# A change to a kernel

A Trainium2 kernel in Tile for eight cores. Each change is traced through the code before it is run; then its result is given, and at the end why.

## The inputs

From the reference program:

~~~python
kernel_name = 'mk_flamingo_gated_d1_seqx_r4_4ac406'
~~~

The reference program's inputs, by name, type and shape, before any split over the cores:

~~~text
x: bfloat16 [128, 128, 256]
ctx_1024: bfloat16 [128, 128, 256]
fside_Bx16xSxS2_0: bfloat16 [128, 16, 128, 128]
g_xattn: bfloat16 [1]
g_ffn: bfloat16 [1]
L0_xattn_Wq: bfloat16 [256, 256]
L0_xattn_bq: bfloat16 [256]
L0_xattn_Aq: bfloat16 [8, 256]
L0_xattn_Bq: bfloat16 [256, 8]
L0_xattn_Wk: bfloat16 [256, 256]
L0_xattn_bk: bfloat16 [256]
L0_xattn_Ak: bfloat16 [8, 256]
L0_xattn_Bk: bfloat16 [256, 8]
L0_xattn_Wv: bfloat16 [256, 256]
L0_xattn_bv: bfloat16 [256]
L0_xattn_Av: bfloat16 [8, 256]
L0_xattn_Bv: bfloat16 [256, 8]
L0_ffn_Wg: bfloat16 [256, 8]
L0_ffn_bg: bfloat16 [8]
L0_ffn_W1: bfloat16 [8, 256, 256]
L0_ffn_b1: bfloat16 [8, 256]
L0_ffn_W2: bfloat16 [8, 256, 256]
L0_ffn_b2: bfloat16 [8, 256]
~~~

## The kernel

This version passes the check below. Lines that stand in the diff are not repeated here, as marked.

~~~python
from concourse import bass, mybir, masks
from concourse.libnrt import ArmIdentity
from concourse.kernels.custom_comms.operand import get_peer_info
from contextlib import ExitStack
F32, BF16, I32, U32 = mybir.dt.float32, mybir.dt.bfloat16, mybir.dt.int32, mybir.dt.uint32
ALU = mybir.AluOpType
ACTF = mybir.ActivationFunctionType
AX = mybir.AxisListType
ET = mybir.EngineType
NB = 16
GA, GB = 8, 6
GC = NB - GA - GB
EPS = 1e-5
BIG = 1e30
LO, HI = 1e-25, 1e25
SLOT = list(range(GA)) + [GA + GC + i for i in range(GB)] + [GA + i for i in range(GC)]
NF = 16
def input_shard_spec():
    return {}
def _chip_cores(n):
    return {ArmIdentity(k, n=n).logical: ArmIdentity(k, n=n).pa for k in range(n)}
def kernel(tc, ins, outs):
    nc = tc.nc
    ins = {k: v[tuple(slice(None) for _ in v.shape)] for k, v in ins.items()}
    x, ctx, bias = ins["x"], ins["ctx_1024"], ins["fside_Bx16xSxS2_0"]
    out = outs[0]
    cores = _chip_cores(128)
    with ExitStack() as st:
# ... lines 29 to 35 stand in the diff
        sm = st.enter_context(tc.tile_pool(name="sm", bufs=2))
        psS = st.enter_context(tc.tile_pool(name="psS", bufs=1, space=bass.MemoryType.PSUM))
        psO = st.enter_context(tc.tile_pool(name="psO", bufs=1, space=bass.MemoryType.PSUM))
        psM = st.enter_context(tc.tile_pool(name="psM", bufs=3, space=bass.MemoryType.PSUM))
        dram = st.enter_context(tc.tile_pool(name="dram", bufs=1, space=bass.MemoryType.DRAM))
        x1 = acts.tile([128, NB, 256], F32, name="x1")
        rcpall = acts.tile([128, NB, 16], F32, name="rcpall")
        OW = NB * 256 + NF
        obuf = acts.tile([128, OW], BF16, name="obuf")
        recv = acts.tile([128, 7, OW], BF16, name="recv")
        def load_xc(b0, n, dyn=None):
# ... lines 47 to 53 stand in the diff
            bt = bpool.tile([128, 4, 512], BF16, name="bt")
            nc.sync.dma_start(out=bt[:], in_=bias[bass.ds(pid * NB + b, 1)].rearrange("o (r h) (q j) k -> (o h q) r (j k)", r=4, j=4))
            return bt
        wl = {}
        for i, n in enumerate("kqv"):
            a = recv[0:8, i, 512:768]
            nc.scalar.dma_start(out=a, in_=ins[f"L0_xattn_A{n}"][:, :])
            bb = recv[:, i, 1024:1040].rearrange("p (c r) -> p c r", c=2)
            nc.scalar.dma_start(out=bb, in_=ins[f"L0_xattn_B{n}"].rearrange("(c o) r -> o c r", c=2))
            w = recv[:, i, 0:512].rearrange("p (c h) -> p c h", c=2)
            nc.sync.dma_start(out=w, in_=ins[f"L0_xattn_W{n}"].rearrange("(c o) h -> o c h", c=2))
            wl[n] = (w, a, bb)
            if i == 0:
                xcs = {0: load_xc(0, 4)}
        bts = {b: load_bias(b) for b in range(3)}
        ident = const.tile([128, 128], BF16, name="ident")
        masks.make_identity(nc, ident[:])
        stage = const.tile([128, 128], BF16, name="stage")
        nc.vector.memset(stage[:], 0.0)
        for i, n in enumerate("qk"):
            nc.gpsimd.dma_start(out=stage[2 * i:2 * i + 2, :].rearrange("c (r j) -> c r j", r=4),
                                in_=ins[f"L0_xattn_b{n}"].rearrange("(r c j) -> c r j", r=4, c=2))
        nc.gpsimd.dma_start(out=stage[4:20, :], in_=ins["L0_ffn_b1"].rearrange("e (c p) -> (e c) p", c=2))
        def row(name, n, key):
            t = const.tile([128, n], BF16, name=name)
            nc.gpsimd.dma_start(out=t[:], in_=ins[key].flatten().rearrange("(o n) -> o n", o=1).broadcast_to((128, n)))
            return t
        g2 = const.tile([128, 2], BF16, name="g2")
        for i, k in enumerate(("g_xattn", "g_ffn")):
            nc.gpsimd.dma_start(out=g2[:, i:i + 1], in_=ins[k].flatten().rearrange("(o n) -> o n", o=1).broadcast_to((128, 1)))
        bvrow = row("bvrow", 256, "L0_xattn_bv")
        ones = const.tile([128, 128], BF16, name="ones")
        nc.gpsimd.memset(ones[:], 1.0)
        trif = const.tile([128, 128], BF16, name="trif")
        nc.gpsimd.affine_select(trif[:], ones[:], pattern=[[1, 128]], base=0, channel_multiplier=-1,
                                compare_op=ALU.is_gt, fill=0.0)
        pidx = const.tile([128, 1], I32, name="pidx")
        nc.gpsimd.iota(pidx[:], pattern=[[0, 1]], base=0, channel_multiplier=1)
        pmask = const.tile([128, 2], F32, name="pmask")
        nc.vector.tensor_scalar(pidx[:], pidx[:], 4, 1, ALU.logical_shift_right, ALU.bitwise_and)
        nc.vector.tensor_copy(pmask[:, 1:2], pidx[:])
        nc.vector.tensor_scalar(pmask[:, 0:1], pmask[:, 1:2], -1.0, 1.0, ALU.mult, ALU.add)
        tg = const.tile([128, 2], F32, name="tg")
        nc.scalar.activation(tg[:], g2[:], ACTF.Tanh)
        wT = {}
        for i, n in enumerate("kqv"):
            w, a, bb = wl[n]
            bT = recv[0:8, i, 768:1024]
            bps = psM.tile([8, 256], BF16, name="pm")
            for c in range(2):
                nc.tensor.transpose(bps[:, c * 128:(c + 1) * 128], bb[:, c, :], ident[:])
            nc.vector.tensor_scalar(bT, bps[:], 2.0, None, ALU.mult)
            wt = const.tile([128, 2, 256], BF16, name=f"wt{n}")
            for hc in range(2):
                ps = psM.tile([128, 256], F32, name="pm")
                for oc in range(2):
                    nc.tensor.matmul(ps[:, oc * 128:(oc + 1) * 128], lhsT=w[:, oc, hc * 128:(hc + 1) * 128], rhs=ident[:],
                                     start=oc == 0, stop=False, skip_group_check=True)
                nc.tensor.matmul(ps[:], lhsT=a[:, hc * 128:(hc + 1) * 128], rhs=bT, start=False, stop=True, skip_group_check=True)
                if n == "v":
                    nc.vector.tensor_scalar(wt[:, hc, :], ps[:], tg[:, 0:1], None, ALU.mult)
                else:
                    nc.vector.tensor_scalar(
                        wt[:, hc, :].rearrange("p (c r j) -> p c r j", c=2, r=4),
                        ps[:].rearrange("p (r c j) -> p c r j", r=4, c=2),
                        0.25 if n == "q" else 1.0, None, ALU.mult)
            wT[n] = wt
        bcols = const.tile([128, 20], F32, name="bcols")
        stp = psM.tile([128, 128], BF16, name="pm")
        nc.tensor.transpose(stp[:], stage[:], ident[:])
        nc.vector.tensor_copy(bcols[:], stp[:, 0:20])
        nc.vector.tensor_scalar(bcols[:, 0:2], bcols[:, 0:2], 0.25, None, ALU.mult)
        bcol = {"q": bcols[:, 0:2], "k": bcols[:, 2:4]}
        b1c = bcols[:, 4:20]
        bvt = const.tile([128, 256], F32, name="bvt")
        nc.vector.tensor_scalar(bvt[:], bvrow[:], tg[:, 0:1], None, ALU.mult)
        bgrow = row("bgrow", 8, "L0_ffn_bg")
        wg = const.tile([128, 2, 8], BF16, name="wg")
        nc.gpsimd.dma_start(out=wg[:], in_=ins["L0_ffn_Wg"].rearrange("(k p) e -> p k e", k=2))
        b2p = const.tile([128, 256], BF16, name="b2p")
        nc.vector.memset(b2p[:], 0.0)
        nc.gpsimd.dma_start(out=b2p[0:8, :], in_=ins["L0_ffn_b2"][:, :])
        b2t = const.tile([128, 2048], BF16, name="b2t")
        vaug = acts.tile([128, 8, 16, 17], BF16, name="vaug")
        nc.gpsimd.memset(vaug[:, :, :, 16:17], 1.0)
        w1 = const.tile([128, 8, 2, 256], BF16, name="w1")
        w2 = const.tile([128, 8, 2, 256], BF16, name="w2")
        ntA, ntB = GA + 7, GB + 7
        xsort = dram.tile([ntA * 128, 256], BF16, name="xsort")
        ysort = {"A": dram.tile([ntA * 128, 256], BF16, name="ysortA"), "B": dram.tile([ntB * 128, 256], BF16, name="ysortB")}
        zt = const.tile([128, 256], BF16, name="zt")
        nc.vector.memset(zt[:], 0.0)
        desc = const.tile([128, 8], F32, name="desc")
        for e in range(8):
            nc.vector.memset(desc[:, e:e + 1], float(8 - e))
        jt = const.tile([128, 16], F32, name="jt")
        ji = const.tile([128, 16], I32, name="ji")
        nc.gpsimd.iota(ji[:], pattern=[[128, 16]], base=0, channel_multiplier=0)
        nc.vector.tensor_copy(jt[:], ji[:])
        bsel = const.tile([128, 8, 128], BF16, name="bsel")
        nc.gpsimd.memset(bsel[:], BIG)
        nc.gpsimd.affine_select(bsel[:], bsel[:], pattern=[[-1, 8], [0, 128]], base=0, channel_multiplier=1,
                                compare_op=ALU.is_equal, fill=0.0)
        nc.vector.memset(obuf[:, NB * 256:OW], 0.0)
        nc.vector.memset(recv[:, :, NB * 256:OW], 0.0)
        def ob(b):
            return obuf[:, SLOT[b] * 256:SLOT[b] * 256 + 256]
        def rsqrt(v, n, tag):
            w = sm.tile([128, n], F32, name=f"rw{tag}")
            nc.vector.tensor_scalar(w[:], v, EPS, None, ALU.add)
            hw = sm.tile([128, n], F32, name=f"rh{tag}")
            nc.vector.tensor_scalar(hw[:], v, EPS, -0.5, ALU.add, ALU.mult)
            y = sm.tile([128, n], F32, name=f"ry{tag}")
            yi = sm.tile([128, n], I32, name=f"ri{tag}")
            nc.vector.tensor_scalar(yi[:], w[:].bitcast(I32), 1, None, ALU.logical_shift_right)
            nc.vector.tensor_scalar(y[:].bitcast(I32), yi[:], -1.0, float(0x5F3759DF), ALU.mult, ALU.add)
            t = sm.tile([128, n], F32, name=f"rt{tag}")
            for _ in range(3):
                nc.vector.tensor_tensor(t[:], y[:], y[:], ALU.mult)
                nc.vector.tensor_tensor(t[:], t[:], hw[:], ALU.mult)
                nc.vector.scalar_tensor_tensor(y[:], t[:], 1.5, y[:], ALU.add, ALU.mult)
            return y
        def layernorm(srcs, dst, tag):
            n = len(srcs)
            mv = sm.tile([128, n, 2], F32, name=f"mv{tag}{n}")
            for i, s in enumerate(srcs):
                s6 = sm.tile([128, 6], F32, name="s6")
                nc.vector.bn_stats(s6[:], s)
                nc.vector.bn_aggr(mv[:, i, :], s6[:])
            rs = rsqrt(mv[:, :, 1], n, f"{tag}{n}")
            for i, s in enumerate(srcs):
                nc.vector.tensor_scalar(dst[:, i, :], s, mv[:, i, 0:1], rs[:, i:i + 1], ALU.subtract, ALU.mult)
        def project(xc, n, va):
# ... lines 187 to 225 stand in the diff
            bt = bts[b]
            S = [psS.tile([128, 512], F32, name=f"S{r}") for r in range(4)]
            for c in range(2):
                for r in range(4):
                    nc.tensor.matmul(S[r][:, c * 256:(c + 1) * 256],
                                     lhsT=kT[c][32 * r:32 * r + 32, i * 128:(i + 1) * 128],
                                     rhs=qbd[c][32 * r:32 * r + 32, :, i * 128:(i + 1) * 128],
                                     start=c == 0, stop=False, skip_group_check=True)
            for r in range(4):
                sv = S[r][:].rearrange("k (p j) -> k p j", j=4)
                for j in range(4):
                    nc.tensor.matmul(sv[:, :, j], lhsT=bt[:, r, j * 128:(j + 1) * 128], rhs=ident[:],
                                     start=False, stop=j == 3, skip_group_check=True)
            P = ppool.tile([128, 4, 512], BF16, name="P")
            for r in range(4):
                nc.scalar.activation(P[:, r, :], S[r][:], ACTF.Exp)
            return P
        def pv(P, va, rcp, xin, x1out):
            O = psO.tile([128, 16, 17], F32, name="O")
            for h in range(16):
                nc.tensor.matmul(O[:, h, :], lhsT=P[:, h // 4, (h % 4) * 128:(h % 4 + 1) * 128], rhs=va[:, h, :],
                                 start=h == 0, stop=h == 15, skip_group_check=True)
            nc.vector.reciprocal(rcp, O[:, :, 16])
            on = sm.tile([128, 16, 16], F32, name="on")
            nc.vector.tensor_tensor(on[:], O[:, :, 0:16], rcp.unsqueeze(2).broadcast_to((128, 16, 16)), ALU.mult)
# ... lines 251 to 270 stand in the diff
            nc.vector.tensor_reduce(mx[:], lg, AX.X, ALU.max)
            eq = sm.tile([128, n, 8], F32, name=f"eq{n}")
            nc.vector.tensor_tensor(eq[:], lg, bl(mx[:]), ALU.is_equal)
            nc.vector.tensor_tensor(eq[:], eq[:], desc[:].unsqueeze(1).broadcast_to((128, n, 8)), ALU.mult)
            nc.vector.tensor_reduce(mx[:], eq[:], AX.X, ALU.max)
            nc.vector.tensor_tensor(oh, eq[:], bl(mx[:]), ALU.is_equal)
        def dispatch(g, lg, x2, nb):
            nt = nb + 7
            bc = lambda t: t.unsqueeze(1).broadcast_to((128, nb, 8))
            oh = sm.tile([128, nb, 8], BF16, name=f"oh{g}")
            onehot(lg[:], nb, oh[:])
            C = psM.tile([128, nb + 1, 8], F32, name="pm")
            nc.tensor.matmul(C[:, 0:nb, :], lhsT=trif[:], rhs=oh[:], start=True, stop=False, skip_group_check=True)
            for i in range(nb):
                nc.tensor.matmul(C[:, i + 1:nb + 1, :], lhsT=ones[:], rhs=oh[:, i:i + 1, :].broadcast_to((128, nb - i, 8)),
                                 start=False, stop=i == nb - 1, skip_group_check=True)
            cnt = sm.tile([128, 8], F32, name="cnt")
            ci = sm.tile([128, 8], I32, name="ci")
            nc.vector.tensor_scalar(ci[:], C[:, nb, :], 127.0, None, ALU.add)
            nc.vector.tensor_scalar(ci[:], ci[:], 7, 7, ALU.logical_shift_right, ALU.logical_shift_left)
            nc.vector.tensor_copy(cnt[:], ci[:])
            incl = sm.tile([128, 8], F32, name="incl")
            zero8 = sm.tile([128, 8], F32, name="zero8")
            nc.vector.memset(zero8[:], 0.0)
            nc.vector.tensor_tensor_scan(incl[:], cnt[:], zero8[:], 0.0, ALU.add, ALU.add)
            base = sm.tile([128, 8], F32, name="base")
            nc.vector.tensor_tensor(base[:], incl[:], cnt[:], ALU.subtract)
            ps_ = sm.tile([128, nb, 8], F32, name=f"ps_{g}")
            nc.vector.tensor_tensor(ps_[:], C[:, 0:nb, :], bc(base[:]), ALU.add)
            nc.vector.tensor_tensor(ps_[:], ps_[:], oh[:], ALU.mult)
            pos = sm.tile([128, nb], U32, name=f"pos{g}")
            posf = sm.tile([128, nb], F32, name=f"posf{g}")
            nc.vector.tensor_reduce(posf[:], ps_[:], AX.X, ALU.add)
            nc.vector.tensor_copy(pos[:], posf[:])
            tj = sm.tile([128, nt, 8], F32, name=f"tj{g}")
            nc.vector.tensor_tensor(tj[:], jt[:, 0:nt].unsqueeze(2).broadcast_to((128, nt, 8)),
                                    incl[:].unsqueeze(1).broadcast_to((128, nt, 8)), ALU.is_ge)
            tef = sm.tile([128, nt], F32, name=f"tef{g}")
            nc.vector.tensor_reduce(tef[:], tj[:], AX.X, ALU.add)
            te = sm.tile([128, nt], I32, name=f"te{g}")
            nc.vector.tensor_scalar(te[:], tef[:], 7.0, None, ALU.min)
            sc = []
            for i in range(nb):
                d = nc.gpsimd.indirect_dma_start(
                    out=xsort[:], out_offset=bass.IndirectOffsetOnAxis(ap=pos[:, i:i + 1], axis=0),
                    in_=x2[:, i, :], in_offset=None)
                for p in sc:
                    tc.declare_no_dep(d.ins, p.ins, reason="positions are unique")
                sc.append(d)
# ... lines 320 to 346 stand in the diff
                nc.gpsimd.indirect_dma_start(
                    out=yt[:], out_offset=None, in_=ysort[g][:],
                    in_offset=bass.IndirectOffsetOnAxis(ap=pos[:, i:i + 1], axis=0))
                eng.tensor_tensor(ob(b0 + i), x1[:, b0 + i, :], yt[:], ALU.add)
        ohp = const.tile([128, 2, 128], BF16, name="ohp")
        nc.vector.memset(ohp[:], 0.0)
        def dense(lg, x2T, n, x1s, outs_):
            N = n * 128
            onehot(lg, n, ohp[:, 0:n, 0:8])
            pt = psM.tile([128, N], BF16, name="pm")
            for i in range(n):
                nc.tensor.transpose(pt[:, i * 128:(i + 1) * 128], ohp[:, i, :], ident[:])
            ohT = sm.tile([128, 256], BF16, name="ohT", bufs=1)[:, 0:N]
            nc.vector.tensor_copy(ohT, pt[:])
            ohm = sm.tile([128, 256], BF16, name="ohm", bufs=1)[:, 0:N]
            nc.vector.tensor_scalar(ohm, pt[:], -1.0, None, ALU.add)
# ... lines 363 to 382 stand in the diff
        first = {"A": 0, "B": GA, "C": GA + GB}
# ... lines 384 to 401 stand in the diff
                    cc.wait_inc(sem, total, acquire=[recv[:]])
                    for r in range(8):
                        src = (obuf if r == 0 else recv[:, r - 1, :])[:, s0 * 256:s1 * 256]
                        b0 = r * NB + first[g]
                        nc.sync.dma_start(out=out[b0:b0 + s1 - s0].rearrange("b q c -> q b c"),
                                          in_=src.rearrange("p (b c) -> p b c", c=256))
        x2s = wk.tile([128, max(GA, GB), 256], BF16, name="x2s", bufs=1)
        x2g = {"A": x2s, "B": x2s,
               "C": wk.tile([128, GC, 256], BF16, name="x2C", bufs=1)}
        lgg = {"A": sm.tile([128, GA, 8], F32, name="lgA", bufs=1), "B": sm.tile([128, GB, 8], F32, name="lgB", bufs=1),
# ... lines 412 to 483 stand in the diff
            nc.vector.tensor_tensor(flb[:], fl[:], obuf[:, NB * 256:NB * 256 + 1], ALU.max)
            fp = psM.tile([128, 1], F32, name="pm")
# ... lines 486 to 499 stand in the diff
                    for c in range(2):
                        for par in range(2):
                            nc.tensor.matmul(S[:, 2 * c + par, :], lhsT=qbd[c][32 * r:32 * r + 32, par, :],
                                             rhs=kT[c][32 * r:32 * r + 32, :], start=c == 0 and par == 0, stop=c == 1 and par == 1,
                                             skip_group_check=True)
                    nc.vector.tensor_tensor(Sb[:, 4 * r:4 * r + 4, :], S[:], bn[:, 4 * r:4 * r + 4, :], ALU.add)
                m = sm.tile([128, 16], F32, name="fbm", bufs=1)
                nc.vector.tensor_reduce(m[:], Sb, AX.X, ALU.max)
                nc.vector.tensor_tensor(Sb, Sb, m[:].unsqueeze(2).broadcast_to((128, 16, 128)), ALU.subtract)
                Pq = recv[:, 1, 0:2048].rearrange("p (h k) -> p h k", h=16)
                nc.scalar.activation(Pq, Sb, ACTF.Exp)
                P = ppool.tile([128, 4, 512], BF16, name="P")
                for r in range(4):
                    pt = psM.tile([128, 512], BF16, name="pm")
                    for h in range(4):
                        nc.tensor.transpose(pt[:, h * 128:(h + 1) * 128], Pq[:, 4 * r + h, :], ident[:])
                    nc.vector.tensor_copy(P[:, r, :], pt[:])
# ... lines 517 to 523 stand in the diff
~~~

## The check

Each version is built for the chip and then run in the instruction-level simulator with its race detector on. The run must end, and the outputs must be finite and agree with the reference within bounds. A version can fail by a data race, a semaphore race, a deadlock, NaN or inf, wrong values, a read of memory that it has not written, or a refusal by the build. The simulator fills memory that was never written with NaN and refuses most reads of bytes that still belong to an earlier tile. Tile gives a tile its slot at its first write; tiles of one tag take their slots in the order in which the code first writes them, while other ready work may be reordered; a deadlock over slots is found when the kernel is built. The race detector takes semaphore waits and drains, with what follows from them, as order. Queue order serves between TensorE's matmuls and transposes, except in the row-tile case below; on another engine it does not order a compute instruction's write after an earlier compute instruction's read, whatever the distance. It also counts as data races, when nothing orders them, two engines on one PSUM bank and 32-partition quadrant, reads included; two matmuls from different row tiles of one tiling mode into one bank and quadrant; and two Pool instructions in which different Q7 cores both read or both write the same 16 partitions, the cores being counted from each operand's start partition. A wait on an engine's compute instruction covers its earlier compute instructions. Most reads of SBUF or PSUM bytes last written under another tensor's name are refused, padding included.

## Change 1, to the kernel above

~~~diff
--- before.py
+++ after.py
@@ -29,7 +29,7 @@
         pid = nc.sync.partition_id()
         const = st.enter_context(tc.tile_pool(name="const", bufs=1))
         acts = st.enter_context(tc.tile_pool(name="acts", bufs=1))
-        io = st.enter_context(tc.tile_pool(name="io", bufs=2))
+        io = st.enter_context(tc.tile_pool(name="io", bufs=3))
         bpool = st.enter_context(tc.tile_pool(name="bpool", bufs=4))
         wk = st.enter_context(tc.tile_pool(name="wk", bufs=2))
         ppool = st.enter_context(tc.tile_pool(name="ppool", bufs=2))
@@ -47,7 +47,7 @@
             s = bass.ds(pid * NB + b0, n) if dyn is None else bass.ds(dyn, n)
             xg = io.tile([128, 4, 256], BF16, name="xg")[:, 0:n, :]
             nc.sync.dma_start(out=xg, in_=x[s].rearrange("b q c -> q b c"))
-            cg = io.tile([128, 4, 256], BF16, name="cg")[:, 0:n, :]
+            cg = io.tile([128, 4, 256], BF16, name="cg", bufs=2)[:, 0:n, :]
             nc.sync.dma_start(out=cg, in_=ctx[s].rearrange("b q c -> q b c"))
             return xg, cg
         def load_bias(b):
@@ -187,39 +187,40 @@
             xg, cg = xc
             N = n * 128
             xn = wk.tile([128, 4, 256], BF16, name="xn", bufs=1)[:, 0:n, :]
-            layernorm([xg[:, i, :] for i in range(n)], xn, "a")
             xT = wk.tile([128, 2, 512], BF16, name="xT", bufs=1)[:, :, 0:N]
             cT = wk.tile([128, 2, 512], BF16, name="cT")[:, :, 0:N]
-            for src, dst in ((cg, cT), (xn, xT)):
+            kT = [wk.tile([128, 512], BF16, name=f"kT{c}")[:, 0:N] for c in range(2)]
+            qbd = [wk.tile([128, 2, 512], BF16, name=f"qbd{c}")[:, :, 0:N] for c in range(2)]
+            def norm():
+                layernorm([xg[:, i, :] for i in range(n)], xn, "a")
+            def tr(src, dst):
                 pt = psM.tile([128, 2, N], BF16, name="pm")
                 for kc in range(2):
                     for i in range(n):
                         nc.tensor.transpose(pt[:, kc, i * 128:(i + 1) * 128], src[:, i, kc * 128:(kc + 1) * 128], ident[:])
                 nc.vector.tensor_copy(dst, pt[:])
-            kT, qbd = [], []
-            for c in range(2):
+            def k(c):
                 pk = psM.tile([128, N], F32, name="pm")
                 for kc in range(2):
                     nc.tensor.matmul(pk[:], lhsT=wT["k"][:, kc, c * 128:(c + 1) * 128], rhs=cT[:, kc, :], start=kc == 0, stop=kc == 1)
-                kt = wk.tile([128, 512], BF16, name=f"kT{c}")[:, 0:N]
-                nc.scalar.activation(kt, pk[:], ACTF.Identity, bias=bcol["k"][:, c:c + 1])
-                kT.append(kt)
+                nc.scalar.activation(kT[c], pk[:], ACTF.Identity, bias=bcol["k"][:, c:c + 1])
+            def q(c):
                 pq = psM.tile([128, N], F32, name="pm")
                 for kc in range(2):
                     nc.tensor.matmul(pq[:], lhsT=wT["q"][:, kc, c * 128:(c + 1) * 128], rhs=xT[:, kc, :], start=kc == 0, stop=kc == 1)
                 qf = wk.tile([128, 512], BF16, name="qf")[:, 0:N]
                 nc.scalar.activation(qf, pq[:], ACTF.Identity, bias=bcol["q"][:, c:c + 1])
-                qb = wk.tile([128, 2, 512], BF16, name=f"qbd{c}")[:, :, 0:N]
                 for par in range(2):
-                    nc.vector.tensor_scalar(qb[:, par, :], qf, pmask[:, par:par + 1], None, ALU.mult)
-                qbd.append(qb)
-            for i in range(n):
+                    nc.vector.tensor_scalar(qbd[c][:, par, :], qf, pmask[:, par:par + 1], None, ALU.mult)
+            def v(i):
                 pv = psM.tile([128, 256], F32, name="pm")
                 for kc in range(2):
                     nc.tensor.matmul(pv[:], lhsT=cT[:, kc, i * 128:(i + 1) * 128], rhs=wT["v"][:, kc, :], start=kc == 0, stop=kc == 1)
                 nc.vector.tensor_tensor(va[:, i, :, 0:16], pv[:].rearrange("p (h d) -> p h d", h=16),
                                         bvt[:].rearrange("p (h d) -> p h d", h=16), ALU.add)
-            return xg, kT, qbd
+            work = [norm, lambda: tr(cg, cT), lambda: tr(xn, xT)]
+            work += [lambda c=c: k(c) for c in range(2)] + [lambda c=c: q(c) for c in range(2)] + [lambda i=i: v(i) for i in range(n)]
+            return (xg, kT, qbd), work
         def scores(b, pr):
             xg, kT, qbd = pr
             i = b % 4
@@ -251,20 +252,23 @@
             nc.gpsimd.tensor_tensor(x1out, on[:].rearrange("p h d -> p (h d)"), xin, ALU.add)
         def pre(x1s, x2, lg):
             n = len(x1s)
-            layernorm(x1s, x2, "f")
-            pt = psM.tile([128, 2, n * 128], BF16, name="pm")
-            for i in range(n):
-                for kc in range(2):
-                    nc.tensor.transpose(pt[:, kc, i * 128:(i + 1) * 128], x2[:, i, kc * 128:(kc + 1) * 128], ident[:])
             x2T = wk.tile([128, 2, 256], BF16, name="x2T")[:, :, 0:n * 128]
-            nc.vector.tensor_copy(x2T, pt[:])
-            L = psM.tile([128, n, 8], F32, name="pm")
-            for i in range(n):
-                for kc in range(2):
-                    nc.tensor.matmul(L[:, i, :], lhsT=x2T[:, kc, i * 128:(i + 1) * 128], rhs=wg[:, kc, :],
-                                     start=i == 0 and kc == 0, stop=i == n - 1 and kc == 1, skip_group_check=True)
-            nc.vector.tensor_tensor(lg, L[:], bgrow[:].unsqueeze(1).broadcast_to((128, n, 8)), ALU.add)
-            return x2T
+            def norm():
+                layernorm(x1s, x2, "f")
+            def tr():
+                pt = psM.tile([128, 2, n * 128], BF16, name="pm")
+                for i in range(n):
+                    for kc in range(2):
+                        nc.tensor.transpose(pt[:, kc, i * 128:(i + 1) * 128], x2[:, i, kc * 128:(kc + 1) * 128], ident[:])
+                nc.vector.tensor_copy(x2T, pt[:])
+            def gate():
+                L = psM.tile([128, n, 8], F32, name="pm")
+                for i in range(n):
+                    for kc in range(2):
+                        nc.tensor.matmul(L[:, i, :], lhsT=x2T[:, kc, i * 128:(i + 1) * 128], rhs=wg[:, kc, :],
+                                         start=i == 0 and kc == 0, stop=i == n - 1 and kc == 1, skip_group_check=True)
+                nc.vector.tensor_tensor(lg, L[:], bgrow[:].unsqueeze(1).broadcast_to((128, n, 8)), ALU.add)
+            return x2T, [norm, tr, gate]
         def onehot(lg, n, oh):
             bl = lambda t: t.unsqueeze(2).broadcast_to((128, n, 8))
             mx = sm.tile([128, n], F32, name=f"mx{n}")
@@ -320,27 +324,45 @@
             xs = wk.tile([128, nt, 256], BF16, name="xs", bufs=1)
             nc.sync.dma_start(out=xs[:], in_=xsort[0:nt * 128, :].rearrange("(t p) c -> p t c", p=128))
             return pos, te, xs
-        def tile_ffn(g, j, te, xs):
-            e = nc.values_load(te[0:1, j:j + 1], engines=[ET.PE, ET.Activation, ET.DVE], min_val=0, max_val=7)
-            pt = psM.tile([128, 2, 128], BF16, name="pm")
-            for kc in range(2):
-                nc.tensor.transpose(pt[:, kc, :], xs[:, j, kc * 128:(kc + 1) * 128], ident[:])
-            xsT = sm.tile([128, 2, 128], BF16, name="xsT", bufs=3)
-            nc.vector.tensor_copy(xsT[:], pt[:])
-            ph = psS.tile([128, 2, 128], F32, name=f"S{j % 2}")
-            for ic in range(2):
+        def tiles(g, nt, te, xs, hooks):
+            es, xsTs, hTs = [], {}, {}
+            def tr(j):
+                if j % 4 == 0:
+                    _, vals = nc.values_load_multi_w_load_instructions(
+                        te[0:1, j:min(j + 4, nt)], engines=[ET.PE, ET.Activation, ET.DVE], min_val=0, max_val=7)
+                    es.extend(vals)
+                pt = psM.tile([128, 2, 128], BF16, name="pm")
                 for kc in range(2):
-                    nc.tensor.matmul(ph[:, ic, :], lhsT=w1[:, bass.ds(e, 1), kc, ic * 128:(ic + 1) * 128].rearrange("p o i -> p (o i)"),
-                                     rhs=xsT[:, kc, :], start=ic == 0 and kc == 0, stop=ic == 1 and kc == 1, skip_group_check=True)
-            hT = sm.tile([128, 2, 128], BF16, name="hT", bufs=3)
-            for ic in range(2):
-                nc.scalar.activation(hT[:, ic, :], ph[:, ic, :], ACTF.Gelu, bias=b1c[:, bass.ds(e * 2 + ic, 1)])
-            py = psS.tile([128, 256], F32, name=f"S{2 + j % 2}")
-            for ic in range(2):
-                nc.tensor.matmul(py[:], lhsT=hT[:, ic, :], rhs=w2[:, bass.ds(e, 1), ic, :].rearrange("p o i -> p (o i)"), start=ic == 0, stop=ic == 1)
-            ysb = sm.tile([128, 256], BF16, name="ysb", bufs=4)
-            nc.vector.scalar_tensor_tensor(ysb[:], py[:], tg[:, 1:2], b2t[:, bass.ds(e * 256, 256)], ALU.mult, ALU.add)
-            nc.sync.dma_start(out=ysort[g][j * 128:(j + 1) * 128, :], in_=ysb[:])
+                    nc.tensor.transpose(pt[:, kc, :], xs[:, j, kc * 128:(kc + 1) * 128], ident[:])
+                xsTs[j] = sm.tile([128, 2, 128], BF16, name="xsT", bufs=4)
+                nc.vector.tensor_copy(xsTs[j][:], pt[:])
+            def mm1(j):
+                e = es[j]
+                ph = psS.tile([128, 2, 128], F32, name=f"S{j % 2}")
+                for ic in range(2):
+                    for kc in range(2):
+                        nc.tensor.matmul(ph[:, ic, :], lhsT=w1[:, bass.ds(e, 1), kc, ic * 128:(ic + 1) * 128].rearrange("p o i -> p (o i)"),
+                                         rhs=xsTs[j][:, kc, :], start=ic == 0 and kc == 0, stop=ic == 1 and kc == 1, skip_group_check=True)
+                hTs[j] = sm.tile([128, 2, 128], BF16, name="hT", bufs=3)
+                for ic in range(2):
+                    nc.scalar.activation(hTs[j][:, ic, :], ph[:, ic, :], ACTF.Gelu, bias=b1c[:, bass.ds(e * 2 + ic, 1)])
+            def mm2(j):
+                e = es[j]
+                py = psS.tile([128, 256], F32, name=f"S{2 + j % 2}")
+                for ic in range(2):
+                    nc.tensor.matmul(py[:], lhsT=hTs[j][:, ic, :], rhs=w2[:, bass.ds(e, 1), ic, :].rearrange("p o i -> p (o i)"), start=ic == 0, stop=ic == 1)
+                ysb = sm.tile([128, 256], BF16, name="ysb", bufs=3)
+                nc.vector.scalar_tensor_tensor(ysb[:], py[:], tg[:, 1:2], b2t[:, bass.ds(e * 256, 256)], ALU.mult, ALU.add)
+                nc.sync.dma_start(out=ysort[g][j * 128:(j + 1) * 128, :], in_=ysb[:])
+            for j in range(nt + 3):
+                if j < nt:
+                    tr(j)
+                if 0 <= j - 2 < nt:
+                    mm1(j - 2)
+                if 0 <= j - 3 < nt:
+                    mm2(j - 3)
+                    for f in hooks.get(j - 3, ()):
+                        f()
         def gather(g, b0, nb, pos, eng):
             for i in range(nb):
                 yt = sm.tile([128, 256], BF16, name="yt", bufs=4)
@@ -363,20 +385,27 @@
             py = psO.tile([128, n, 256], F32, name="O")
             for i in range(n):
                 nc.tensor.matmul(py[:, i, :], lhsT=ohT[:, i * 128:(i + 1) * 128], rhs=b2p[:], start=i == 0, stop=False, skip_group_check=True)
-            for e in range(8):
+            hTs = {}
+            def mm1(e):
                 ph = psS.tile([128, 2, N], F32, name=f"S{e % 4}")
                 for ic in range(2):
                     for kc in range(2):
                         nc.tensor.matmul(ph[:, ic, :], lhsT=w1[:, e, kc, ic * 128:(ic + 1) * 128], rhs=x2T[:, kc, :],
                                          start=ic == 0 and kc == 0, stop=False, skip_group_check=True)
                     nc.tensor.matmul(ph[:, ic, :], lhsT=bsel[:, e, :], rhs=ohm, start=False, stop=ic == 1, skip_group_check=True)
-                hT = sm.tile([128, 2, 256], BF16, name="hTd", bufs=2)[:, :, 0:N]
+                hTs[e] = sm.tile([128, 2, 256], BF16, name="hTd", bufs=3)[:, :, 0:N]
                 for ic in range(2):
-                    nc.scalar.activation(hT[:, ic, :], ph[:, ic, :], ACTF.Gelu, bias=b1c[:, 2 * e + ic:2 * e + ic + 1])
+                    nc.scalar.activation(hTs[e][:, ic, :], ph[:, ic, :], ACTF.Gelu, bias=b1c[:, 2 * e + ic:2 * e + ic + 1])
+            def mm2(e):
                 for i in range(n):
                     for ic in range(2):
-                        nc.tensor.matmul(py[:, i, :], lhsT=hT[:, ic, i * 128:(i + 1) * 128], rhs=w2[:, e, ic, :],
+                        nc.tensor.matmul(py[:, i, :], lhsT=hTs[e][:, ic, i * 128:(i + 1) * 128], rhs=w2[:, e, ic, :],
                                          start=False, stop=e == 7 and i == n - 1 and ic == 1, skip_group_check=True)
+            for e in range(10):
+                if e < 8:
+                    mm1(e)
+                if e >= 2:
+                    mm2(e - 2)
             for i in range(n):
                 nc.vector.scalar_tensor_tensor(outs_[i], py[:, i, :], tg[:, 1:2], x1s[i], ALU.mult, ALU.add)
         span = {"A": (0, GA, 0), "C": (GA, GA + GC, 0), "B": (GA + GC, NB, NF)}
@@ -384,18 +413,16 @@
         def cols(g):
             s0, s1, f = span[g]
             return slice(s0 * 256, s1 * 256 + f)
-        def send(g, sem, cc):
-            for arm in tc.SwitchCoreId([ET.Pool], n=128):
+        def ship(g, sem, cc, enter):
+            s0, s1, _ = span[g]
+            for arm in tc.SwitchCoreId([ET.Pool, ET.SP], n=128):
                 me = arm.logical % 8
+                base = arm.logical - me
                 if me != 0:
-                    info = get_peer_info(arm.pa, cores[arm.logical - me])
+                    info = get_peer_info(arm.pa, cores[base])
                     cc.remote_dma(recv[:, me - 1, cols(g)], obuf[:, cols(g)], remote_sem=sem,
                                   pid=info.peer_pid, routing_id=info.peer_routing_id, dma_engine_mask=info.peer_dma_mask)
-        def receive(g, sem, cc, enter):
-            s0, s1, _ = span[g]
-            for arm in tc.SwitchCoreId([ET.Pool, ET.SP], n=128):
-                if arm.logical % 8 == 0:
-                    base = arm.logical
+                else:
                     if enter:
                         cc.wait_entry_barrier(synchronizes=[recv[:]])
                     total = sum(bin(get_peer_info(cores[base + r], cores[base]).peer_dma_mask).count("1") for r in range(1, 8))
@@ -412,72 +439,85 @@
                "C": sm.tile([128, GC, 8], F32, name="lgC", bufs=1)}
         def group(b):
             return "A" if b < GA else "B" if b < GA + GB else "C"
-        def finish_pv(b, pr, P):
-            pv(P, vaug[:, b % 8], rcpall[:, b, :], pr[0][:, b % 4, :], x1[:, b, :])
+        prs, Ps, x2Ts = {}, {}, {}
+        fill = {b: [] for b in range(NB + 3)}
+        def plan_project(pg, s):
+            prs[pg], w = project(xcs[pg], 4, vaug[:, 4 * (pg % 2):4 * (pg % 2) + 4])
+            w[0]()
+            fill[s] += w[1:3]
+            fill[s + 1] += w[3:5]
+            fill[s + 2] += w[5:7]
+            fill[s + 3] += w[7:11]
+        def finish_pv(b):
+            pv(Ps[b], vaug[:, b % 8], rcpall[:, b, :], prs[b // 4][0][:, b % 4, :], x1[:, b, :])
             if b % 2 == 1:
                 g = group(b)
                 i = b - 1 - first[g]
-                r = pre([x1[:, b - 1, :], x1[:, b, :]], x2g[g][:, i:i + 2, :], lgg[g][:, i:i + 2, :])
-                return r
-        def attend(b, state):
-            if b % 4 == 0 and b + 4 < NB:
-                xcs[b // 4 + 1] = load_xc(b + 4, 4)
+                x2Ts[b], w = pre([x1[:, b - 1, :], x1[:, b, :]], x2g[g][:, i:i + 2, :], lgg[g][:, i:i + 2, :])
+                w[0]()
+                return w[1:]
+            return None
+        def attend(b):
             if b + 3 < NB:
                 bts[b + 3] = load_bias(b + 3)
-            P = scores(b, state["pr"][b // 4])
+            if b % 4 == 2 and b + 6 < NB:
+                xcs[b // 4 + 2] = load_xc(4 * (b // 4) + 8, 4)
+            if b % 4 == 0 and b + 4 < NB:
+                plan_project(b // 4 + 1, b)
+            Ps[b] = scores(b, prs[b // 4])
             if b > 0:
-                finish_pv(*state["prev"])
-            state["prev"] = (b, state["pr"][b // 4], P)
-            if b % 4 == 1 and b + 3 < NB:
-                pg = b // 4 + 1
-                state["pr"][pg] = project(xcs[pg], 4, vaug[:, 4 * (pg % 2):4 * (pg % 2) + 4])
-        state = {"pr": {0: project(xcs[0], 4, vaug[:, 0:4])}}
+                w = finish_pv(b - 1)
+                if w is not None:
+                    fill[b + 1].append(w[0])
+                    fill[b + 2].insert(0, w[1])
+            for f in fill[b]:
+                f()
+        xcs[1] = load_xc(4, 4)
+        prs[0], w0 = project(xcs[0], 4, vaug[:, 0:4])
+        for f in w0:
+            f()
         with tc.collective(replica_groups=[list(range(8))], shared_outs=[recv[:]], sems=3) as cc:
             sA, sB, sC = cc.sems
-            st.enter_context(tc.manual_schedule(engines={ET.Activation, ET.SP}))
-            for b in range(GA + 1):
-                attend(b, state)
+            st.enter_context(tc.manual_schedule(engines={ET.Activation, ET.SP, ET.PE}))
+            d = {}
+            for b in range(NB):
                 if b == 1:
                     nc.sync.dma_start(out=b2t[:], in_=ins["L0_ffn_b2"].flatten().rearrange("(o n) -> o n", o=1).broadcast_to((128, 2048)))
                     nc.vector.tensor_scalar(b2t[:], b2t[:], tg[:, 1:2], None, ALU.mult)
-                if b in (2, 3):
-                    h = ntA // 2 if b == 2 else ntA - ntA // 2
-                    r0 = 0 if b == 2 else ntA // 2
+                if b in (4, 5):
+                    h = ntA // 2 if b == 4 else ntA - ntA // 2
+                    r0 = 0 if b == 4 else ntA // 2
                     nc.sync.dma_start(out=xsort[r0 * 128:(r0 + h) * 128, :].rearrange("(t p) c -> p t c", p=128),
                                       in_=zt[:].rearrange("p (t c) -> p t c", t=1).broadcast_to((128, h, 256)))
-                if 4 <= b < 8:
-                    w, n = ((w1, "1"), (w2, "2"))[b // 6]
+                if 8 <= b < 12:
+                    w, n = ((w1, "1"), (w2, "2"))[(b - 8) // 2]
                     h = 4 * (b % 2)
                     nc.sync.dma_start(out=w[:, h:h + 4], in_=ins[f"L0_ffn_W{n}"][h:h + 4].rearrange("e (k p) i -> p e k i", k=2))
-            posA, teA, xsA = dispatch("A", lgg["A"], x2g["A"], GA)
-            attend(GA + 1, state)
-            attend(GA + 2, state)
-            for j in range(ntA):
-                tile_ffn("A", j, teA, xsA)
+                attend(b)
+                if b == GA + 2:
+                    d["A"] = dispatch("A", lgg["A"], x2g["A"], GA)
+            def flag():
+                ok = sm.tile([128, NB * 16], BF16, name="okt", bufs=1)
+                rv = rcpall[:].rearrange("p b h -> p (b h)")
+                nc.vector.tensor_scalar(ok[:], rv, LO, None, ALU.is_ge)
+                nc.vector.scalar_tensor_tensor(ok[:], rv, HI, ok[:], ALU.is_le, ALU.mult)
+                okm = sm.tile([128, 1], F32, name="okm", bufs=1)
+                nc.vector.tensor_reduce(okm[:], ok[:], AX.X, ALU.min)
+                nc.vector.tensor_scalar(obuf[:, NB * 256:NB * 256 + 1], okm[:], -1.0, 1.0, ALU.mult, ALU.add)
+            def dispatchB():
+                d["B"] = dispatch("B", lgg["B"], x2g["B"], GB)
+            wC = finish_pv(NB - 1)
+            for f in fill[NB]:
+                f()
+            posA, teA, xsA = d["A"]
+            tiles("A", ntA, teA, xsA, {2: [dispatchB], 4: [wC[0]], 7: [wC[1]], 9: [flag]})
             gather("A", 0, GA, posA, nc.gpsimd)
-            attend(GA + 3, state)
-            attend(GA + 4, state)
-            send("A", sA, cc)
-            attend(GA + 5, state)
-            attend(GA + 6, state)
-            receive("A", sA, cc, True)
-            posB, teB, xsB = dispatch("B", lgg["B"], x2g["B"], GB)
-            attend(GA + 7, state)
-            x2TC = finish_pv(*state["prev"])
-            ok = sm.tile([128, NB * 16], BF16, name="okt", bufs=1)
-            rv = rcpall[:].rearrange("p b h -> p (b h)")
-            nc.vector.tensor_scalar(ok[:], rv, LO, None, ALU.is_ge)
-            nc.vector.scalar_tensor_tensor(ok[:], rv, HI, ok[:], ALU.is_le, ALU.mult)
-            okm = sm.tile([128, 1], F32, name="okm", bufs=1)
-            nc.vector.tensor_reduce(okm[:], ok[:], AX.X, ALU.min)
-            nc.vector.tensor_scalar(obuf[:, NB * 256:NB * 256 + 1], okm[:], -1.0, 1.0, ALU.mult, ALU.add)
-            for j in range(ntB):
-                tile_ffn("B", j, teB, xsB)
+            ship("A", sA, cc, True)
+            posB, teB, xsB = d["B"]
+            tiles("B", ntB, teB, xsB, {})
             gather("B", GA, GB, posB, nc.vector)
-            send("B", sB, cc)
-            dense(lgg["C"][:], x2TC, GC, [x1[:, GA + GB + i, :] for i in range(GC)], [ob(GA + GB + i) for i in range(GC)])
-            send("C", sC, cc)
-            receive("B", sB, cc, False)
+            ship("B", sB, cc, False)
+            dense(lgg["C"][:], x2Ts[NB - 1], GC, [x1[:, GA + GB + i, :] for i in range(GC)], [ob(GA + GB + i) for i in range(GC)])
             fl = sm.tile([128, 1], F32, name="fl", bufs=1)
             nc.vector.tensor_reduce(fl[:], recv[:, :, NB * 256:NB * 256 + 1].rearrange("p r o -> p (r o)"), AX.X, ALU.max)
             flb = sm.tile([128, 1], BF16, name="flb", bufs=1)
@@ -486,14 +526,16 @@
             nc.tensor.matmul(fp[:], lhsT=ones[:], rhs=flb[:], start=True, stop=True)
             fi = sm.tile([128, 1], I32, name="fi", bufs=1)
             nc.vector.tensor_copy(fi[:], fp[:])
-            receive("C", sC, cc, False)
+            ship("C", sC, cc, False)
         bad = nc.values_load(fi[0:1, 0:1], min_val=0, max_val=128)
         with tc.If(bad > 0):
             with tc.For_i(0, 128) as b:
                 xc = load_xc(0, 1, dyn=b)
                 bn = recv[:, 0, 0:2048].rearrange("p (h k) -> p h k", h=16)
                 nc.sync.dma_start(out=bn, in_=bias[bass.ds(b, 1)].rearrange("o h q k -> (o q) h k"))
-                xg, kT, qbd = project(xc, 1, vaug[:, 0:1])
+                (xg, kT, qbd), w = project(xc, 1, vaug[:, 0:1])
+                for f in w:
+                    f()
                 Sb = x1[:, 2:10, :].rearrange("p b c -> p (b c)").rearrange("p (h k) -> p h k", h=16)
                 for r in range(4):
                     S = psS.tile([128, 4, 128], F32, name=f"S{r}")
@@ -517,7 +559,9 @@
                 pv(P, vaug[:, 0], rcpall[:, 0, :], xg[:, 0, :], x1[:, 0, :])
                 x2f = wk.tile([128, 1, 256], BF16, name="x2f", bufs=1)
                 lgf = sm.tile([128, 1, 8], F32, name="lgf", bufs=1)
-                x2Tf = pre([x1[:, 0, :]], x2f[:], lgf[:])
+                x2Tf, w = pre([x1[:, 0, :]], x2f[:], lgf[:])
+                for f in w:
+                    f()
                 of = sm.tile([128, 256], BF16, name="of", bufs=1)
                 dense(lgf[:], x2Tf, 1, [x1[:, 0, :]], [of[:]])
                 nc.sync.dma_start(out=out[bass.ds(b, 1)].rearrange("o q c -> (o q) c"), in_=of[:])
~~~

### Trace

**Step 1. The hunks in order.**
- `io` goes to bufs=3 and `cg` is pinned to 2, so `xg` has 3 slots.
- `project` returns a list of closures; tags xn, xT, cT, kT0/1, qbd0/1, qf and pm.
- `pre` returns `[norm, tr, gate]`; tags x2T and pm.
- `tile_ffn` becomes `tiles`, a skewed loop with hooks; tags pm, xsT (4), S0..S3, hT (3), ysb (4 to 3).
- `dense` is skewed by two, with hTd 3.
- `send` and `receive` merge into `ship`.
- The main loop is a plan over `fill`. PE joins `manual_schedule`. Dispatch A follows `attend(10)`. Dispatch B is a hook inside tiles A.
- The fallback loop runs the closures at once.

**Step 2. xg, cg and bias slots.** xg0 and xg1 are loaded before the loop, xg2 at b=2, xg3 at b=6. xg3 takes xg0's slot, whose last reader is `pv` of block 3, emitted at b=4. cg2 at b=2 takes cg0's slot, read by `tr(cg, cT)` before the loop. cg3 at b=6 takes cg1's, read at b=0 through `fill[s] += w[1:3]`. `bts[b + 3]` takes the slot of block b-1, whose scores precede it. None of these lets a later SP load block something it needs.

**Step 3. project's spread.** At b=0, group 1 gets transposes in fill[0], k in fill[1], q in fill[2], v in fill[3]; scores(4) come at b=4. Middle: group 2 is planned at b=4, with kT written in fill[5]; its slot was group 0's, last read by scores(3). v goes to vaug 0..3 at b=7, after `pv` of block 3 at b=4. Last: group 3 is planned at b=8, with v at b=11 into vaug 4..7, after `pv` of block 7 at b=8. Each closure binds its own c or i by default argument, and `work` captures one call's tiles. The order holds.

**Step 4. pre's spread and x2s.** `finish_pv(b)` runs `w[0]()` at once, in `attend(b+1)`. For b=7 the norm runs in attend(8), its transpose in fill[9], its gate in fill[10]. So A's logits are complete at the end of attend(10), and `if b == GA + 2:` dispatches there.

Does anything write x2s before that dispatch? `x2g = {"A": x2s, "B": x2s, ...}` is one tile. In attend(10), `w = finish_pv(b - 1)` handles block 9: group B, `i = b - 1 - first[g]` = 8 - 8 = 0. Its norm writes `x2s[:, 0:2, :]` from blocks 8 and 9. Only afterwards does dispatch A emit `in_=x2[:, i, :]` for i=0..7. In program order the scatter for i=0 and 1 therefore follows the overwrite, and the dependency tracker preserves that order. Positions computed for blocks 0 and 1 receive the normalised rows of blocks 8 and 9. The FFN result for blocks 0 and 1 would be finite and wrong. That is a value fault if execution is reached.

**Step 5. Tiles A, pipeline alone.** ntA = 8 + 7 = 15, and the loop runs j=0..17. At j=0..1 only `tr` runs; at j=2, tr(2), mm1(0); at j=3, tr(3), mm1(1), mm2(0). Four xsT buffers cover tr(j) ahead of mm1(j-2). hT with 3 covers mm1 one ahead of mm2. Without hooks each ysb drains by an SP store, so the loop advances. The last trip, j=17, runs mm2(14).

**Step 6. The hook at 2.** In trip j=5 the order is tr(5), mm1(3), mm2(2), then `dispatchB`. Dispatch ends with:
`xs = wk.tile([128, nt, 256], BF16, name="xs", bufs=1)` and `nc.sync.dma_start(out=xs[:], in_=xsort[...])`.
xsB shares the single slot of xsA. Can xsA be released by then? Its readers are `nc.tensor.transpose(pt[:, kc, :], xs[:, j, ...])` for j=0..14; at this point only j=0..5 have been emitted. So the SP load of xsB must wait for tr(14).

**Step 7. What stands behind that load on SP.** SP is in `manual_schedule(engines={ET.Activation, ET.SP, ET.PE})`, taken as keeping the written order. The Trainium skill's DMA page says the semaphore wait is done by the issuing sequencer before dispatch, so an SP load that waits holds later SP DMAs. Those are the `ysort` stores of tiles 3, 4, and so on.
- ysb has bufs=3. Tiles 0, 1, 2 were stored before the load, so tiles 3, 4, 5 get slots, but their stores are stuck.
- Trip 9: tr(9), mm1(7), mm2(6). py6 takes S2 after the DVE read of py4, so the matmul runs. The DVE write to ysb6 needs ysb3's store and stalls.
- Trip 10: tr(10), mm1(8), mm2(7). py7 takes S3, free after the DVE read of py5; its evacuation stalls likewise.
- Trip 11: tr(11), mm1(9), mm2(8). py8 needs S2, still held by py6, because psS has bufs=1. PE stops here.
- tr(12), tr(13) and tr(14) stand behind mm2(8) on PE, which is now in manual order too.

The cycle is: xsB load → release of xsA → tr(14) → mm2(8) → DVE read of py6 → ysb slot → store of ysb3 on SP → xsB load.

**Step 8. Could free scheduling break it?** DVE and Pool may be reordered, but every link there is a data or slot dependency. PE could pass mm2(8) only if PE were not held in order, and SP could pass the load only if SP were not. Both engines are named in the manual set. The old code had dispatch B after all of tiles A, so no such load was pending.

**Step 9. Remaining places.** dense: hTd 3 with skew two, mm1(e) before mm2(e-2), ph tags e%4; no loop. ship: on the root the SP waits come after the A stores and before B's; peers send without needing the root's B work, so this is no cycle. Legality of `values_load_multi_w_load_instructions` is not shown. The fallback runs its closures in the old order.

**Step 10. Weighing.** Two faults stand. The xs slot cycle is closed by printed lines under manual PE and SP order, and a slot deadlock is found while the kernel is built. The x2s overwrite would show only in outputs, after a run. The deadlock is therefore expected first, with wrong values as the fallback if the manual order is looser than taken.

Verdict before the run: it deadlocks (chance of passing: 3 in 100).

### Result

The version deadlocked.

~~~text
concourse.bass_interp.DeadlockException: Deadlock detected!
Tile ysb_2299 (needed by I-2300, InstTensorScalarPtr from kernel.py::355) is waiting for a slot of tag 'ysb' (without tag= or offset=, a tile's tag is its name) of pool 'sm' (bufs=3); all of that tag's slots are held by ysb_2197, ysb_2216, ysb_2280.
Tile S2_2340 (needed by I-2341, InstMatmult from kernel.py::353) is waiting for a slot of tag 'S2' (without tag= or offset=, a tile's tag is its name) of pool 'psS' (bufs=1); all of that tag's slots are held by S2_2296.
Tile xs_2179 (needed by I-2180, InstDMACopy from kernel.py::325) is waiting for a slot of tag 'xs' (without tag= or offset=, a tile's tag is its name) of pool 'wk' (bufs=1); all of that tag's slots are held by xs_1529.
If the tiles on a line above must be live at the same time, raise bufs= for their tag or give some of them another tag.
Core 0, ins I-2199, InstDMACopy from kernel.py::356 deadlocked waiting for instruction I-2180, InstDMACopy from kernel.py::325 to start in instruction I-2199
Core 0, ins I-2218, InstDMACopy from kernel.py::356 deadlocked waiting for instruction I-2199, InstDMACopy from kernel.py::356 to start in instruction I-2218
Core 0, ins I-2282, InstDMACopy from kernel.py::356 deadlocked waiting for instruction I-2218, InstDMACopy from kernel.py::356 to start in instruction I-2282
Core 0, ins I-2301, InstDMACopy from kernel.py::356 deadlocked waiting for instruction I-2300, InstTensorScalarPtr from kernel.py::355 to complete in instruction I-2301
Core 0, ins I-2319, InstTensorScalarPtr from kernel.py::355 deadlocked waiting for instruction I-2300, InstTensorScalarPtr from kernel.py::355 to start in instruction I-2319
Core 0, ins I-2320, InstDMACopy from kernel.py::356 deadlocked waiting for instruction I-2319, InstTensorScalarPtr from kernel.py::355 to complete in instruction I-2320
[cut]
~~~

## Trying a fix

Step 7 found the cycle: xs_2179 wants the slot of xs_1529, I-2199, I-2218 and I-2282 queue behind I-2180, ysb_2299 and S2_2340 starve. The repair supplies tr(14) before that load, without a second xs. Step 4's x2s overwrite is mended too.

~~~diff
--- before.py
+++ after.py
@@ -470,5 +470,8 @@
                 if w is not None:
                     fill[b + 1].append(w[0])
-                    fill[b + 2].insert(0, w[1])
+                    if b == GA:
+                        fill[b + 1].append(w[1])
+                    else:
+                        fill[b + 2].insert(0, w[1])
             for f in fill[b]:
                 f()
@@ -495,5 +498,5 @@
                     nc.sync.dma_start(out=w[:, h:h + 4], in_=ins[f"L0_ffn_W{n}"][h:h + 4].rearrange("e (k p) i -> p e k i", k=2))
                 attend(b)
-                if b == GA + 2:
+                if b == GA + 1:
                     d["A"] = dispatch("A", lgg["A"], x2g["A"], GA)
             def flag():
@@ -511,5 +514,5 @@
                 f()
             posA, teA, xsA = d["A"]
-            tiles("A", ntA, teA, xsA, {2: [dispatchB], 4: [wC[0]], 7: [wC[1]], 9: [flag]})
+            tiles("A", ntA, teA, xsA, {4: [wC[0]], 7: [wC[1]], 9: [flag], 11: [dispatchB]})
             gather("A", 0, GA, posA, nc.gpsimd)
             ship("A", sA, cc, True)
~~~

Hook 11 runs in trip 14 after tr(14), so the xs load waits for nothing behind it on PE. Group A's last gate now runs in fill[9], and dispatch A reads x2s before block 9's norm writes it. No tile grows. The risk is a fault the deadlock hid: registers of the fourfold load, or a race in ship. Chance of passing: 77 in 100.

The patched version passed the check.

The run confirms that the build orders all instructions and that the outputs agree; the patched version was not run on a chip. It cures the fault. Dispatch B stays inside tiles A but begins nine trips later, in trip 14, so only the last trips are left to overlap with it. Group A's last gate loses one block of spread. The `x2s` hunks were not run alone, so their need is shown by the code only.

## Why change 1 failed

The rule, from the code and the message: a load waiting for a slot holds everything written after it on a manually ordered queue, so what frees the slot must not depend on any of that. The original kernel had the same load but called `dispatch("B", ...)` after the last `tile_ffn("A", ...)`, so A's reads and stores came first.

The second rule comes from the code alone: two groups may share the same bytes of one tile only if the first group's last read of them is written before the second group's first write to them. The original kernel dispatched A before `attend(GA + 1, state)`, hence before block 9's norm.

On a chip. The build stops while the instructions are being ordered, so no program exists and nothing reaches a chip.

The trace in hindsight. Steps 6 and 7 decided it.

A false statement stands in step 9: "The fallback runs its closures in the old order". The old `project` ran k0, q0, k1, q1, while the new list runs k0, k1, q0, q1. It has no bearing on the result.

Step 4's second fault is real in the code, though no run showed it: the deadlock stopped the build first. The patched version lacks it, since block 7's gate runs in `fill[9]` and dispatch A follows `attend(9)`, before `finish_pv(9)` writes `x2s`.

Step 9's doubt over `values_load_multi_w_load_instructions` is settled by the pass, since the patched version keeps that call. Step 7 took the manual order as holding the queue; the message confirms it for SP.

To carry over. When a load moves to an earlier place on a manually ordered queue, check whether the slot that it takes is still used by work written after it, and whether that work depends on anything queued behind the load.
